# A change to a kernel

A Trainium2 kernel in raw Bass. Each change is traced through the code before it is run; then its result is given, and at the end why.

## The inputs

The reference program's inputs, by name, type and shape:

~~~text
L0_attn_a_hidden_states: float32 [2, 1024, 128]
L0_attn_a_norm_w: float32 [128]
L0_attn_a_W_in: float32 [128, 512]
L0_attn_a_conv_w: float32 [256, 1, 4]
L0_attn_a_W_x: float32 [256, 96]
L0_attn_a_W_dt: float32 [64, 256]
L0_attn_a_b_dt: float32 [256]
L0_attn_a_A_log: float32 [256, 16]
L0_attn_a_D_param: float32 [256]
L0_attn_a_W_out: float32 [256, 128]
L0_attn_b_W_query: float32 [128, 128]
L0_attn_b_W_key: float32 [128, 128]
L0_attn_b_W_value: float32 [128, 128]
L0_ffn_W1: float32 [128, 512]
L0_ffn_b1: float32 [512]
L0_ffn_quantum_phases: float32 [512]
L0_ffn_quantum_weights_real: float32 [512]
L0_ffn_quantum_weights_imag: float32 [512]
L0_ffn_W2: float32 [512, 128]
L0_ffn_b2: float32 [128]
~~~

## The kernel

This version passes the check below. Parts that the changes do not touch are left out, as marked.

~~~python
from contextlib import ExitStack
import numpy as np
import concourse.bass as bass
from concourse import mybir
ALU = mybir.AluOpType
ACT = mybir.ActivationFunctionType
AX_X = mybir.AxisListType.X
F32 = mybir.dt.float32
BF16 = mybir.dt.bfloat16
P = 128
BATCH, SEQ, D = 2, 1024, 128
TILES = SEQ // P
E, NST, RANK, KCONV = 256, 16, 64, 4
EH = E // P
F = 512
FC = F // P
CH = 512
NCH = SEQ // CH
TPC = CH // P
B_ROWS, C_ROWS, LOW_ROWS = (0, 64, 96), 32, 96
SLOTS = 4
STEPS = NST * EH
NPT = 4
# ... lines 24 to 41 left out
ALONE = (
    [("x_in", 0)] + convolved(0, 0) + [("taps", 0), ("x_out", 0, 1), ("x_out", 0, 0), ("softplus_tables", 0)]
    + [("norm_rest", 0), ("xdb", 0), ("xdb_out", 0), ("dt", 0, 0), ("dt", 0, 1), ("softplus", 0)]
    + [("b3_high", 0), ("b3_rest", 0), ("b3_mid", 0), ("b3_low", 0), ("du", 0)]
)
BESIDE = [
# ... lines 48 to 56 left out
    [("softplus", 1), ("norm", 1, 5), ("b3_rest", 1), ("turn", 3), ("x", 2, 0, 0)],
    [("du", 1), ("b3_mid", 1), ("turned", 3), ("x", 2, 0, 1)],
# ... lines 59 to 65 left out
    [("x_out", 3, 1), ("silu", 2), ("x1", 1)],
    [],
    [("xdb", 2)],
    [("xdb_out", 2), ("xdb", 3)],
    [("xdb_out", 3), ("b3_high", 2), ("dt", 2, 0), ("dt", 2, 1)],
    [("dt", 3, 0), ("b3_rest", 2)],
    [("softplus", 2), ("b3_mid", 2)],
    [("b3_low", 2)],
    [("z", 2, 0), ("z", 2, 1), ("b3_high", 3)],
    outs("z", 2) + [("z", 3, 0), ("du", 2)],
    [("z", 3, 1), ("half_turn", 0)],
    outs("z", 3) + [("half_turned", 0)],
    [],
    [],
]
HALVES = [("norm2", 0, 0), ("norm2", 0, 1), ("norm3", 0, 0), ("norm3", 0, 1), ("norm4", 0, 0), ("norm2", 1, 0),
          ("norm2", 1, 1), ("norm4", 0, 1), ("norm3", 1, 0), ("norm3", 1, 1), ("norm4", 1, 0), ("norm4", 1, 1)]
GROUPS = [h for h in HALVES if h[0] != "norm3"]
ROOTS_FIRST = 5
HT = TILES // 2
KEY = (4, 7, 10, 14, 17, 21, 24, 27)
PROJECT = 20
Y_OF_U = ((2, 3), (2, 3), (6, 9), (3, 7))
def key_tile_at(m, after):
    return KEY.index(m - after) if m - after in KEY else None
MIDWAY = {17: [("x", 3, 1, 1)], 24: [("dt", 3, 1)]}
NORM_PARTS = 3
for _p in range(NORM_PARTS):
    BESIDE[24].append(("half_norm", 0, _p))
def side_use(step):
    name, k = step[:2]
    if name == "half_turn":
        return [("half", k, 1)]
    if name in ("turn", "xdb"):
        return [(name, k, 1)]
    if name == "x_in":
        return [("x1", k, 1)]
    if name in ("z", "dt") or name == "x" and step[3] == 0:
        return [(f"{name}{step[2]}", k, 1)]
    return []
SIDE_USES = (
    sum((side_use(s) for s in TURN_FIRST + ALONE), [])
    + sum((side_use(s) for n in range(NST + 4) for s in MIDWAY.get(n, []) + BESIDE[n]), []) + [("out", 0, 1)]
    + sum((side_use(s) for n in range(NST + 4, 2 * NST) for s in MIDWAY.get(n, []) + BESIDE[n]), []) + [("out", 1, 1)]
    + [("half", 1, 1), ("half", 2, 1), ("qkv", (0, 0), 3), ("half", 3, 1), ("qkv", (0, 1), 3), ("out", 2, 1),
       ("half", 4, 1), ("half", 5, 1), ("out", 3, 1), ("half", 6, 1), ("half", 7, 1),
       ("half", 8, 1), ("qkv", (1, 0), 3), ("half", 9, 1), ("qkv", (1, 1), 3), ("half", 10, 1), ("half", 11, 1)]
# ... lines 113 to 118 stand in the diff
    for _i in range(_n):
        _bank = FIXED.get((_s, _b), SIDE + (BANK[-1] - SIDE + 1) % 3 if BANK else SIDE)
        BEFORE.append(len(BANK) - BANK[::-1].index(_bank) if _bank in BANK else 0)
        BANK.append(_bank)
    DONE[_s, _b] = len(BANK)
def build(nc, hidden, norm_w, w_in, conv_w, w_x, w_dt, b_dt, a_log, d_param, w_out,
          w_q, w_k, w_v, w1, b1, phases, q_real, q_imag, w2, b2, out):
    with ExitStack() as ctx:
        def sb(name, shape, dt=F32):
            return ctx.enter_context(nc.sbuf_tensor(name, shape, dt))
        def sem(name):
            return ctx.enter_context(nc.semaphore(name))
        x_tok = sb("x_tok", [P, BATCH * TILES, D])
# ... lines 132 to 138 stand in the diff
        w1_sb = sb("w1_sb", [P, F])
        w2_sb = sb("w2_sb", [P, FC, D])
# ... lines 141 to 157 stand in the diff
        trig = sb("trig", [P, 8, FC])
# ... lines 159 to 169 stand in the diff
        var_ln = sb("var_ln", [P, TILES])
        minus_half = sb("minus_half", [P, TILES])
        minus_one = sb("minus_one", [P, TILES])
        shift = sb("shift", [P, TILES])
        rstd = sb("rstd", [P, TILES])
        rstd2 = sb("rstd2", [P, TILES])
        one_rstd = sb("one_rstd", [P, TILES])
        minus_mean_rstd = sb("minus_mean_rstd", [P, TILES])
        u = sb("u", [P, BATCH, EH, SEQ])
        zs = sb("zs", [P, BATCH, EH, SEQ])
        delta = sb("delta", [P, BATCH, EH, SEQ])
        du = sb("du", [P, BATCH, EH, SEQ])
        xdb = sb("xdb", [P, SEQ])
        ebuf = sb("ebuf", [P, SEQ])
        sbuf_ = sb("sbuf_", [P, EH, SEQ])
        s2buf = sb("s2buf", [P, EH, SEQ])
# ... lines 186 to 192 stand in the diff
        rsum = sb("rsum", [P, 2])
        mx = sb("mx", [P, 2])
# ... lines 195 to 200 stand in the diff
        part = whole
        jbuf, sn, act_sb = as_slots(zs[:, 0, :, :]), as_slots(delta[:, 0, :, :]), as_slots(u[:, 0, :, :])
        pm = jbuf[:, :, :].rearrange("p (a s) t -> p a (s t)", a=2)
        pT = sn[:, :, :].rearrange("p (a s) (i d) -> p a (s i) d", a=2, d=P)
        vt = ebuf[:, :].rearrange("p (i d) -> p i d", d=D)
        def qT(b):
            return du[:, b, 0, :]
        def kT(b):
            return du[:, b, 1, :]
        bc_dram = nc.dram_tensor("bc_scratch", [BATCH, 2 * NST, SEQ], F32, kind="Internal").ap()
        ps = ctx.enter_context(nc.psum_tensor("ps", [P, 8, CH], F32))
        x_loaded = [sem(f"x_loaded{b}") for b in range(BATCH)]
        mamba_w_loaded = sem("mamba_w_loaded")
        x_rest_loaded = sem("x_rest_loaded")
        win_loaded = sem("win_loaded")
        wx_loaded = sem("wx_loaded")
        conv_w_loaded = sem("conv_w_loaded")
        taps_loaded = sem("taps_loaded")
        theta_loaded = sem("theta_loaded")
        sel_made = sem("sel_made")
        convolved_alone = sem("convolved_alone")
        small_w_loaded = sem("small_w_loaded")
        late_w_loaded = sem("late_w_loaded")
        consts_made = sem("consts_made")
        wproj_ready = sem("wproj_ready")
        wdt_cleared = sem("wdt_cleared")
        pool_chain = sem("pool_chain")
        act_chain = sem("act_chain")
        dve_chain = sem("dve_chain")
        win_scaled = sem("win_scaled")
        diag_ready = sem("diag_ready")
        trig_args = sem("trig_args")
        trig_done = sem("trig_done")
        a_exp = sem("a_exp")
        a_ready = sem("a_ready")
        side_filled = sem("side_filled")
        side_copied = sem("side_copied")
        xn_ready = sem("xn_ready")
        x1_ready = sem("x1_ready")
        x1_scales = sem("x1_scales")
        mamba_added = sem("mamba_added")
        var_ready = sem("var_ready")
        root_ready = sem("root_ready")
        wconv_ready = sem("wconv_ready")
        u_ready = sem("u_ready")
        z_ready = sem("z_ready")
        b3_high = sem("b3_high")
        b3_rest_ready = sem("b3_rest_ready")
        b3_mid_ready = sem("b3_mid_ready")
        b3_ready = sem("b3_ready")
        du_ready = sem("du_ready")
        c_stored = sem("c_stored")
        c_loaded = sem("c_loaded")
        dA_ready = sem("dA_ready")
        B_ready = sem("B_ready")
        dbu_ready = sem("dbu_ready")
        b_loaded = sem("b_loaded")
        pool_dbu_ready = sem("pool_dbu_ready")
        h_ready = sem("h_ready")
        prod_ready = sem("prod_ready")
        y_added = sem("y_added")
        y2_ready = sem("y2_ready")
        hid_in_psum = sem("hid_in_psum")
        part_ready = sem("part_ready")
        turns_ready = sem("turns_ready")
        whole_ready = sem("whole_ready")
        sin_ready = sem("sin_ready")
        q_ready = sem("q_ready")
        act_ready = sem("act_ready")
        act_used = sem("act_used")
        out_read = sem("out_read")
        scores_ready = sem("scores_ready")
        mx_ready = sem("mx_ready")
        negm_ready = sem("negm_ready")
        probs_ready = sem("probs_ready")
        rinv_ready = sem("rinv_ready")
        pT_in_psum = sem("pT_in_psum")
        pT_low = sem("pT_low")
        pT_high = sem("pT_high")
        attn_out = sem("attn_out")
        attn_added = sem("attn_added")
        x_final = sem("x_final")
        stored = sem("stored")
        class Chain:
            def __init__(self, eng, s):
                self.eng, self.s, self.n = eng, s, 0
            def add(self, ins):
                ins.then_inc(self.s, 1)
                self.n += 1
            def wait(self):
                self.eng.wait_ge(self.s, self.n)
            def link(self, ins):
                self.add(ins)
                self.wait()
        def is0(v):
            return isinstance(v, int) and v == 0
        x_dram = hidden.rearrange("b (t p) d -> b p t d", p=P)
        out_dram = out.rearrange("b (t p) d -> b p t d", p=P)
        def x_of(b):
            return x_tok[:, b * TILES:(b + 1) * TILES, :]
        def half_of(b, h):
            return x_of(b)[:, h * HT:(h + 1) * HT, :]
        def flat(ap):
            return ap.rearrange("p a t -> p (a t)")
        def cols(k):
            return slice(k % NCH * CH, (k % NCH + 1) * CH)
        def b3_full(k):
            return xdb[:, cols(k)]
        def xT_of(b):
            return xnT[:, b, KCONV - 1:]
        def turned_out(i):
            last = max([-1] + [j for j in range(i) if HALVES[j][2] == HALVES[i][2]])
            return DONE["half", last] if last >= 0 else DONE["turn", NCH + HALVES[i][2]]
        win_v = win_sb[:, :].rearrange("k (s p c) -> k s c p", s=2, c=EH)
        wconv_v = wconv[:, :, :].rearrange("k j (p c) -> k j c p", c=EH)
        wdt_v = wdt_sb[:, :].rearrange("k (p c) -> k c p", c=EH)
        w1_v = w1_sb[:, :].rearrange("k (p c) -> k c p", c=FC)
        convw_v = convw_sb.rearrange("q (p c k) -> q k c p", c=EH, k=KCONV)
        N_WIN, N_SMALL, N_MAMBA, N_LATE = 2, 3, 1 + RANK // NST, 9
        block = ctx.enter_context(nc.Block())
        @block.sync
        def _(sp):
            sp.dma_start(half_of(0, 0), x_dram[0][:, 0:HT, :]).then_inc(x_loaded[0], 16)
            sp.dma_start(theta[:, :], phases.rearrange("(p c) -> p c", c=FC)).then_inc(theta_loaded, 16)
            sp.dma_start(normw_sb[:, :], norm_w.rearrange("(p o) -> p o", o=1)).then_inc(win_loaded, 16)
            sp.dma_start(win_sb[:, :], w_in).then_inc(win_loaded, 16)
            sp.dma_start(convw_sb, conv_w.rearrange("e o k -> (e o k)").partition_broadcast(P)).then_inc(conv_w_loaded, 16)
            sp.dma_start(wx_sb[:, :, :], w_x.rearrange("(p c) r -> p c r", c=EH)).then_inc(wx_loaded, 16)
            sp.dma_start(a_sb[:, :, :], a_log.rearrange("(p c) n -> p c n", c=EH)).then_inc(small_w_loaded, 16)
            sp.dma_start(bdt_sb[:, :], b_dt.rearrange("(p c) -> p c", c=EH)).then_inc(small_w_loaded, 16)
            sp.dma_start(dpar_sb[:, :], d_param.rearrange("(p c) -> p c", c=EH)).then_inc(small_w_loaded, 16)
            sp.dma_start(taps[:, :, :], conv_w.rearrange("(p c) o k -> p c (o k)", c=EH)).then_inc(taps_loaded, 16)
            sp.dma_start(half_of(0, 1), x_dram[0][:, HT:, :]).then_inc(x_rest_loaded, 16)
            sp.wait_ge(wdt_cleared, 1)
            for j in range(RANK // NST):
                sp.dma_start(wdt_sb[32 * j + NST:32 * (j + 1), :], w_dt[j * NST:(j + 1) * NST, :]).then_inc(mamba_w_loaded, 16)
            sp.dma_start(wout_sb[:, :, :], w_out.rearrange("(p c) d -> p c d", c=EH)).then_inc(mamba_w_loaded, 16)
            sp.dma_start(x_of(1), x_dram[1]).then_inc(x_loaded[1], 16)
            for dst, src in ((b1_sb, b1), (wr_sb, q_real), (wi_sb, q_imag)):
                sp.dma_start(dst[:, :], src.rearrange("(p c) -> p c", c=FC)).then_inc(late_w_loaded, 16)
            sp.dma_start(b2_sb[:, :], b2.partition_broadcast(P)).then_inc(late_w_loaded, 16)
            sp.dma_start(w1_sb[:, :], w1).then_inc(late_w_loaded, 16)
            sp.dma_start(w2_sb[:, :, :], w2.rearrange("(p c) d -> p c d", c=FC)).then_inc(late_w_loaded, 16)
            for dst, src in ((wq_sb, w_q), (wk_sb, w_k), (wv_sb, w_v)):
                sp.dma_start(dst[:, :], src).then_inc(late_w_loaded, 16)
            for q in range(BATCH * NCH):
                b, c = q // NCH, q % NCH
                sp.wait_ge(side_copied, DONE["xdb", q])
                sp.dma_start(bc_dram[b, NST:, c * CH:(c + 1) * CH], xdb[C_ROWS:C_ROWS + NST, cols(q)]).then_inc(c_stored, 16)
                sp.dma_start(bc_dram[b, 0:NST, c * CH:(c + 1) * CH], xdb[0:NST, cols(q)]).then_inc(c_stored, 16)
                sp.wait_ge(c_stored, 32 * (q + 1))
# ... lines 352 to 360 stand in the diff
                    sp.dma_start(c_all[:, 2 * g:2 * g + 2, :], src).then_inc(c_loaded, 16)
                    sp.wait_ge(c_loaded, 16 * (q * NST // 2 + g + 1))
            finals = [g for g in GROUPS if g[0] == "norm4"]
            for i, (_, b, h) in enumerate(finals):
                sp.wait_ge(x_final, i + 1)
                sp.dma_start(out_dram[b][:, h * HT:(h + 1) * HT, :], half_of(b, h)).then_inc(stored, 16)
            sp.wait_ge(stored, 16 * len(finals))
        @block.gpsimd
        def _(pool):
            chain = Chain(pool, pool_chain)
            g = nc.gpsimd
            g.memset(to_whole[:, :], ROUND).then_inc(pool_chain, 1)
            chain.n += 1
            chain.link(g.memset(ident[:, :], 0.0))
            g.affine_select(out=ident[:, :], in_=ident[:, :], compare_op=ALU.not_equal, fill=1.0, base=0,
                            pattern=[[-1, P]], channel_multiplier=1).then_inc(consts_made, 1)
            chain.link(g.memset(minus_half[:, :], -0.5))
            chain.link(g.memset(minus_one[:, :], -1.0))
            g.memset(wdt_sb[:, :], 0.0).then_inc(wdt_cleared, 1)
            def selected(row):
                return ident[:, row:row + NST]
            pool.wait_ge(consts_made, 1)
            g.tensor_tensor(sel[:, :], selected(B_ROWS[0]), selected(B_ROWS[1]), ALU.add).then_inc(sel_made, 1)
            pool.wait_ge(sel_made, 1)
            g.tensor_tensor(sel[:, :], sel[:, :], selected(B_ROWS[2]), ALU.add).then_inc(sel_made, 1)
            pool.wait_ge(sel_made, 2)
            g.tensor_copy(bsel[:, :, :], sel[:, :].unsqueeze(2).to_broadcast([P, NST, P])).then_inc(consts_made, 1)
            def root(n):
                if n < ROOTS_FIRST:
                    lo, hi = ((0, HT), (HT, TILES), (0, TILES), (0, TILES), (0, TILES))[n]
                    src, dst = (var_ln, rstd) if n in (2, 4) else (var_eps, rstd2)
                else:
                    h = HALVES[n - ROOTS_FIRST][2]
                    lo, hi, src, dst = h * HT, (h + 1) * HT, var_eps, rstd
                pool.wait_ge(var_ready, n + 1)
                g.tensor_tensor(dst[:, lo:hi], src[:, lo:hi], minus_half[:, lo:hi], ALU.pow).then_inc(root_ready, 1)
            def normalise(i):
                _, b, h = HALVES[i]
                lo, hi = h * HT, (h + 1) * HT
                root(ROOTS_FIRST + i)
                pool.wait_ge(root_ready, ROOTS_FIRST + i + 1)
                chain.link(g.tensor_tensor(shift[:, lo:hi], mv[:, lo:hi, 0], rstd[:, lo:hi], ALU.mult))
                chain.link(g.tensor_tensor(shift[:, lo:hi], shift[:, lo:hi], minus_one[:, lo:hi], ALU.mult))
                pool.wait_ge(side_filled, turned_out(i))
                for t in range(lo, hi):
                    ins = g.tensor_scalar(xn[:, t, :], x_of(b)[:, t, :], rstd[:, t:t + 1], shift[:, t:t + 1], ALU.mult, ALU.add)
                ins.then_inc(xn_ready, 1)
            root(0)
            pool.wait_ge(wx_loaded, 16)
            for row in B_ROWS:
                g.tensor_copy(wproj[:, :, row:row + NST], wx_sb[:, :, RANK:RANK + NST])
            g.tensor_copy(wproj[:, :, C_ROWS:C_ROWS + NST], wx_sb[:, :, RANK + NST:])
            for j in range(RANK // NST):
                ins = g.tensor_copy(wproj[:, :, 32 * j + NST:32 * (j + 1)], wx_sb[:, :, j * NST:(j + 1) * NST])
            ins.then_inc(wproj_ready, 1)
            root(1)
            root(2)
            def products(q, i, r):
                k = i * (2 * NPT) + (q * STEPS + 2 * r)
                c_row = flat(c_all[:, bass.ds(i * NPT + r, 1), :])
                for h in range(EH):
                    if h == 0 and r % 2 == 0:
                        pool.wait_ge(c_loaded, i * 32 + (16 * (q * NST // 2 + r // 2 + 1)))
                    pool.wait_ge(h_ready, k + (h + 1))
                    if not (q == 0 and is0(i) and r < 2):
                        pool.wait_ge(y_added, k + (h + 1 - SLOTS))
                    if not isinstance(i, int):
# ... lines 428 to 438 stand in the diff
                    root(k)
                elif name == "half_norm" and args[0] == NORM_PARTS - 1:
                    normalise(k)
                elif name == "du" and k >= NCH:
                    delta_u(k)
            def delta_u(k):
                b = k // NCH
                pool.wait_ge(side_copied, DONE["dt1", k])
                g.tensor_tensor(du[:, b, :, cols(k)], delta[:, b, :, cols(k)], u[:, b, :, cols(k)], ALU.mult).then_inc(du_ready, 1)
            def beside(n):
                for st in BESIDE[n]:
                    step(*st)
            for q in range(NCH):
                for n in range(NST):
                    products(q, n // NPT, n % NPT)
                    beside(NST * q + n)
            root(ROOTS_FIRST + 1)
            normalise(2)
            normalise(3)
            for m in range(2 * NST):
                products(NCH + m // NST, m % NST // NPT, m % NPT)
                if m == 5:
                    delta_u(NCH + 1)
                if m == 23:
                    normalise(4)
                elif m == 28:
                    normalise(5)
            root(ROOTS_FIRST + 6)
            normalise(7)
            root(ROOTS_FIRST + 8)
            root(ROOTS_FIRST + 9)
            normalise(10)
            root(ROOTS_FIRST + 11)
        @block.scalar
        def _(act):
            chain = Chain(act, act_chain)
            s = nc.scalar
            def exp_tables():
                s.preload_act_table_set("natural_log_exp_and_others")
            def softplus_tables():
                s.preload_act_table_set("softplus")
            def silu_sin_tables():
                s.preload_act_table_set("silu_and_others")
            def copy_out(use, dsts, bias=None, func=None, uses=1, first=0):
                for t, dst in enumerate(dsts):
                    w = FIRST[use] + first + t
                    act.wait_ge(side_filled, w + 1)
                    src = ps[:, BANK[w], :]
                    if func is not None and bias is None:
                        s.activation(dst, src, func).then_inc(side_copied, 1)
                    elif func is not None:
                        s.activation(dst, src, func, bias=bias).then_inc(side_copied, 1)
                    else:
                        s.copy(dst, src).then_inc(side_copied, uses)
            def halves(ap):
                return [ap[:, t * CH:(t + 1) * CH] for t in range(2)]
# ... lines 495 to 497 left out
            def step(name, k, *args):
# ... lines 499 to 503 left out
                elif name in ("x_out", "z_out"):
                    h = args[0]
                    if (name, k, h) == ("x_out", 0, 1):
                        act.wait_ge(convolved_alone, KCONV)
# ... lines 508 to 538 left out
                elif name == "b3_mid" and k:
                    act.wait_ge(b3_rest_ready, k + 1)
                    s.copy(b3[B_ROWS[1]:, b, cols(k)], b3_rest[B_ROWS[1]:, :]).then_inc(b3_mid_ready, 1)
# ... lines 542 to 553 left out
            def decays(q, i, r):
                b, c = q // NCH, q % NCH
                k = i * (2 * NPT) + (q * STEPS + 2 * r)
                for h in range(EH):
                    if not (q == 0 and is0(i) and r == 0):
                        act.wait_ge(h_ready, k + (h - 1))
                    s.activation(ps[:, DA + h, :], delta[:, b, h, c * CH:(c + 1) * CH], ACT.Exp,
                                 scale=a_sb[:, h, bass.ds(i * NPT + r, 1)]).then_inc(dA_ready, 1)
                    if c == 0 and not (is0(i) and r == 0):
                        sl = (2 * r + h - 2) % SLOTS
                        s.copy(state[:, bass.ds(i * (2 * NPT) + (2 * r + h - 2), 1)], hs[:, sl, CH - 1:CH])
            def last_states(q):
                for j in range(STEPS - 2, STEPS):
                    act.wait_ge(h_ready, q * STEPS + j + 1)
                    chain.add(s.copy(state[:, j:j + 1], hs[:, j % SLOTS, CH - 1:CH]))
            def mamba_out(q):
                copy_out(("out", q), [y2[:, 0, :]])
            def ffn(groups, aside):
                units = [FC * g_ + f for g_ in groups for f in range(FC)]
                late = {0: (1, 4), 2: (1,), 6: ()}[groups[0]]
                def turns(U):
                    act.wait_ge(hid_in_psum, U + 1)
                    s.activation(turn[:, U % SLOTS, :], ps[:, UP[(U - units[0]) % 3], :], ACT.Identity, bias=b1_turns[:, U % FC:U % FC + 1],
                                 scale=TENTH_TURN).then_inc(turns_ready, 1)
                def whole_turns(U):
                    act.wait_ge(turns_ready, U + 1)
                    s.activation(whole[:, U % SLOTS, :], turn[:, U % SLOTS, :], ACT.Identity, bias=to_whole[:, :]).then_inc(whole_ready, 1)
                def sine(U):
                    act.wait_ge(part_ready, U + 1)
                    s.activation(sn[:, U % SLOTS, :], part[:, U % SLOTS, :], ACT.Sin, scale=-2 * PI_LO).then_inc(sin_ready, 1)
# ... lines 584 to 627 left out
            for q in range(NCH):
                act.wait_ge(du_ready, q + 1)
                for n in range(NST):
                    decays(q, n // NPT, n % NPT)
# ... lines 632 to 645 left out
            act.wait_ge(q_ready, 2 * FC)
            for m in range(2 * NST):
# ... lines 648 to 650 left out
                decays(q, n // NPT, n % NPT)
# ... lines 652 to 711 left out
        def _(dve):
# ... lines 713 to 719 left out
            def twice_normed(lo, hi):
                chain.wait()
                v_.tensor_scalar(var_eps[:, lo:hi], mv[:, lo:hi, 1], 1.0 + RMS_EPS, RMS_EPS * LN_EPS, ALU.mult, ALU.add).then_inc(var_ready, 1)
# ... lines 723 to 739 left out
            def normalise(b, dst, scale, lo, hi, signal, every):
                for t in range(lo, hi):
                    ins = v_.tensor_scalar(dst[:, t, :], x_of(b)[:, t, :], mv[:, t, 0:1], scale[:, t:t + 1],
                                           ALU.subtract, ALU.mult)
# ... lines 744 to 753 left out
            def norm_step(b, p):
# ... lines 755 to 759 left out
                elif p == 5:
# ... lines 761 to 764 left out
                    v_.scalar_tensor_tensor(minus_mean_rstd[:, :], mv[:, :, 0], -1.0, rstd[:, :], ALU.mult, ALU.mult).then_inc(x1_scales, 1)
# ... lines 766 to 768 left out
            def step(name, k, *args):
                b = k // NCH
                if name == "norm":
                    norm_step(k, *args)
                elif name == "taps":
                    taps_alone()
                elif name == "norm_rest":
                    norm_rest()
                elif name == "coef":
                    coefficients()
                elif name == "half_norm":
                    half_norm(k, args)
                elif name == "x1" and k:
                    dve.wait_ge(x1_scales, k + 1)
                    for t in range(TILES):
                        ins = v_.tensor_scalar(x_of(k)[:, t, :], x_of(k)[:, t, :], one_rstd[:, t:t + 1], minus_mean_rstd[:, t:t + 1],
                                               ALU.mult, ALU.add)
                    ins.then_inc(x1_ready, 1)
                elif name == "b3_high" and k == 0:
                    dve.wait_ge(side_copied, DONE["xdb", k])
                    v_.tensor_copy(b3[:, b, cols(k)], b3_full(k)).then_inc(b3_high, 1)
                elif name == "b3_mid" and k == 0:
                    dve.wait_ge(b3_rest_ready, k + 1)
                    v_.tensor_copy(b3[B_ROWS[1]:, b, cols(k)], b3_rest[B_ROWS[1]:, :]).then_inc(b3_mid_ready, 1)
                elif name == "b3_rest":
                    dve.wait_ge(b3_high, k + 1)
                    if k:
                        dve.wait_ge(b3_ready, k)
                    low = slice(B_ROWS[1], P)
                    v_.tensor_tensor(b3_rest[low, :], b3_full(k)[low, :], b3[low, b, cols(k)], ALU.subtract).then_inc(b3_rest_ready, 1)
                elif name == "b3_low":
                    dve.wait_ge(b3_mid_ready, k + 1)
                    low = b3[LOW_ROWS:, b, cols(k)]
                    v_.tensor_tensor(low, b3_rest[LOW_ROWS:, :], low, ALU.subtract).then_inc(b3_ready, 1)
                elif name == "du" and k < NCH:
                    if k:
                        dve.wait_ge(side_copied, DONE["dt1", k])
                        v_.tensor_tensor(du[:, b, :, cols(k)], delta[:, b, :, cols(k)], u[:, b, :, cols(k)], ALU.mult).then_inc(du_ready, 1)
                        return
                    for h in range(EH):
                        dve.wait_ge(side_copied, DONE[f"dt{h}", k])
                        ins = v_.tensor_tensor(du[:, b, h, cols(k)], delta[:, b, h, cols(k)], u[:, b, h, cols(k)], ALU.mult)
                    ins.then_inc(du_ready, 1)
            def beside(n):
                for st in BESIDE[n]:
                    step(*st)
            def drive(q, i, r):
                b, c = q // NCH, q % NCH
                for h in range(EH):
                    if h == 0:
# ... lines 819 to 835 stand in the diff
                    if not (q == 0 and is0(i) and r < 2):
                        dve.wait_ge(prod_ready, k + (h + 1 - SLOTS))
                    initial = 0.0 if c == 0 else state[:, bass.ds(i * (2 * NPT) + (2 * r + h), 1)]
                    v_.tensor_tensor_scan(hs[:, sl, :], ps[:, DA + h, :], dbu[:, sl, :], initial, ALU.mult, ALU.add)\
                        .then_inc(h_ready, 1)
            def first_drive(q):
                dve.wait_ge(du_ready, q + 1)
                drive(q, 0, 0)
            def scan_state(q, i, r):
                first = (q, i, r) == (0, 0, 0)
                if first:
                    scan(q, i, r)
                if not (isinstance(i, int) and i * NPT + r == NST - 1):
                    drive(q, i + (r + 1) // NPT, (r + 1) % NPT)
                if q % NCH and i * NPT + r == 1:
                    gate(q - 1)
                if not first:
                    scan(q, i, r)
            def gate(q):
                b, c = q // NCH, q % NCH
                dve.wait_ge(y_added, STEPS * (q + 1))
                dve.wait_ge(z_ready, b + 1)
                for h in range(EH):
                    v_.tensor_tensor(y2[:, h, :], ps[:, YY + h, :], zs[:, b, h, c * CH:(c + 1) * CH], ALU.mult).then_inc(y2_ready, 1)
            def add_mamba(q):
                b, c = q // NCH, q % NCH
                dve.wait_ge(x1_ready, b + 1)
                xs = flat(x_of(b)[:, TPC * c:TPC * (c + 1), :])
                if q % NCH:
                    dve.wait_ge(side_filled, DONE["out", q])
                    src = ps[:, BANK[FIRST["out", q]], :]
                else:
                    dve.wait_ge(side_copied, DONE["out", q])
                    src = y2[:, 0, :]
                v_.tensor_tensor(xs, src, xs, ALU.add).then_inc(mamba_added, 1)
                dve.wait_ge(mamba_added, q + 1)
            def half_normalise(i):
                _, b, h = HALVES[i]
                root_known(ROOTS_FIRST + i)
                dve.wait_ge(xn_ready, 2 * BATCH + i)
                dve.wait_ge(side_filled, turned_out(i))
                normalise(b, xn, rstd, h * HT, (h + 1) * HT, xn_ready, HT)
            def ffn(groups, aside):
                units = [FC * g_ + f for g_ in groups for f in range(FC)]
                def minus_part(U):
                    sl = U % SLOTS
                    dve.wait_ge(whole_ready, U + 1)
                    v_.scalar_tensor_tensor(part[:, sl, :], whole[:, sl, :], ROUND, turn[:, sl, :], ALU.subtract, ALU.subtract)\
                        .then_inc(part_ready, 1)
                def quantum(U):
                    sl, f = U % SLOTS, U % FC
                    dve.wait_ge(sin_ready, U + 1)
                    if U >= SLOTS:
                        dve.wait_ge(act_used, U - SLOTS + 1)
                    v_.scalar_tensor_tensor(act_sb[:, sl, :], sn[:, sl, :], coef[:, f:f + 1], ps[:, UP[(U - units[0]) % 3], :], ALU.mult, ALU.add)\
                        .then_inc(q_ready, 1)
                def relu(U):
                    sl, f = U % SLOTS, U % FC
                    dve.wait_ge(q_ready, U + 1)
                    v_.tensor_scalar(act_sb[:, sl, :], act_sb[:, sl, :], b1_sb[:, f:f + 1], 0.0, ALU.add, ALU.max).then_inc(act_ready, 1)
                def add_out(g_):
                    norm, b, h = GROUPS[g_]
                    dve.wait_ge(act_used, FC * (g_ + 1))
# ... lines 899 to 906 left out
                for n in range(n_units + lag):
# ... lines 908 to 919 left out
                    if n >= lag and units[n - lag] % FC == FC - 1:
                        add_out(units[n - lag] // FC)
            def row_max(J, par, bank):
# ... lines 923 to 925 left out
                v_.tensor_scalar(negm[:, par:par + 1], mx[:, par:par + 1], -QK, None, ALU.mult).then_inc(negm_ready, 1)
# ... lines 927 to 931 left out
            def add_attention(J, par, bank):
# ... lines 933 to 935 left out
                v_.scalar_tensor_tensor(xs, ps[:, bank, 0:D], rinv[:, par:par + 1], xs, ALU.mult, ALU.add).then_inc(attn_added, 1)
            v_.memset(xnT[:, :, 0:KCONV - 1], 0.0)
# ... lines 938 to 942 left out
            chain.link(v_.tensor_scalar(kk, theta[:, :], INV_2PI, ROUND, ALU.mult, ALU.add))
            chain.link(v_.tensor_scalar(kk, kk, ROUND, None, ALU.subtract))
            chain.link(v_.scalar_tensor_tensor(r, kk, -C1, theta[:, :], ALU.mult, ALU.add))
            chain.link(v_.scalar_tensor_tensor(r, kk, -C2, r, ALU.mult, ALU.add))
            chain.link(v_.scalar_tensor_tensor(rho[:, :], kk, -C3, r, ALU.mult, ALU.add))
# ... lines 948 to 950 left out
            v_.tensor_scalar(win_sb[:, :], win_sb[:, :], normw_sb[:, :], None, ALU.mult).then_inc(win_scaled, 1)
            dve.wait_ge(conv_w_loaded, 16)
            dve.wait_ge(win_scaled, 1)
            def scaled_taps(h):
                for tap in range(KCONV):
                    v_.tensor_tensor(wconv_v[:, tap, h, :], win_v[:, 0, h, :], convw_v[:, tap, h, :], ALU.mult).then_inc(wconv_ready, 1)
            scaled_taps(0)
            chain.link(v_.tensor_scalar(kk, rho[:, :], np.pi / 2, None, ALU.add))
            chain.link(v_.tensor_scalar(r, kk, np.pi, -TWO_PI, ALU.is_gt, ALU.mult))
            chain.link(v_.tensor_tensor(kk, kk, r, ALU.add))
            chain.add(v_.tensor_scalar(rho_turns[:, :], rho[:, :], INV_2PI, None, ALU.mult))
            chain.add(v_.tensor_scalar(trig[:, 0, :], rho[:, :], PI_LO, -PI_LO, ALU.min, ALU.max))
            v_.tensor_scalar(trig[:, 1, :], kk, PI_LO, -PI_LO, ALU.min, ALU.max).then_inc(trig_args, 1)
            dve.wait_ge(a_exp, 1)
            v_.tensor_scalar(a_sb[:, :, :], a_sb[:, :, :], -1.0, None, ALU.mult).then_inc(a_ready, 1)
            def taps_alone():
                dve.wait_ge(taps_loaded, 16)
                dve.wait_ge(side_filled, DONE["x1", 0])
                src, dst = ps[:, BANK[FIRST["x1", 0]], :], u[:, 0, 1, 0:CH]
                v_.tensor_scalar(dst, src, taps[:, 1, KCONV - 1:KCONV], None, ALU.mult).then_inc(convolved_alone, 1)
                for d in range(1, KCONV):
                    dve.wait_ge(convolved_alone, d)
                    v_.scalar_tensor_tensor(dst[:, d:], src[:, :CH - d], taps[:, 1, KCONV - 1 - d:KCONV - d], dst[:, d:],
                                            ALU.mult, ALU.add).then_inc(convolved_alone, 1)
            def norm_rest():
# ... lines 976 to 985 left out
                for h in range(EH):
                    v_.tensor_scalar(diag_d[:, h, :], ident[:, :], dpar_sb[:, h:h + 1], None, ALU.mult).then_inc(diag_ready, 1)
            def coefficients():
                dve.wait_ge(late_w_loaded, 16 * N_LATE)
                dve.wait_ge(trig_done, 1)
                chain.link(v_.tensor_tensor(trig[:, 6, :], trig[:, 5, :], wr_sb[:, :], ALU.mult))
                chain.link(v_.tensor_tensor(trig[:, 7, :], trig[:, 4, :], wi_sb[:, :], ALU.mult))
                chain.link(v_.tensor_tensor(trig[:, 6, :], trig[:, 6, :], trig[:, 7, :], ALU.add))
                chain.link(v_.tensor_tensor(trig[:, 6, :], trig[:, 6, :], wi_sb[:, :], ALU.mult))
                chain.link(v_.tensor_scalar(coef[:, :], trig[:, 6, :], 0.1, None, ALU.mult))
                chain.link(v_.scalar_tensor_tensor(b1_turns[:, :], b1_sb[:, :], TENTH_TURN, rho_turns[:, :], ALU.mult, ALU.add))
# ... lines 997 to 999 left out
            for q in range(NCH):
                for n in range(NST):
                    scan_state(q, n // NPT, n % NPT)
# ... lines 1003 to 1007 left out
            def aside(n, j):
                if (n, j) == (4, 1):
                    step("b3_rest", 2 * NCH - 1)
# ... lines 1011 to 1024 left out
            for m in range(2 * NST):
                q, n = NCH + m // NST, m % NST
                scan_state(q, n // NPT, n % NPT)
# ... lines 1028 to 1098 left out
        def _(pe):
# ... lines 1100 to 1112 left out
            def step(name, k, *args):
# ... lines 1114 to 1126 left out
                elif name == "x":
                    h, part = args
                    use = (f"x{h}", k)
                    if (k, h, part) == (1, 1, 0):
                        pe.wait_ge(wconv_ready, EH * KCONV)
# ... lines 1132 to 1134 left out
                    for tap in (2 * part, 2 * part + 1):
                        if k == 0 and h == 0:
                            pe.wait_ge(wconv_ready, tap + 1)
                        ins = mm(ps[:, bank, :], wconv_v[:, tap, h, :], xnT[:, b, tap + c * CH:tap + (c + 1) * CH],
                                 start=(tap == 0), stop=(tap == KCONV - 1))
# ... lines 1140 to 1167 left out
            def b_row(q, i, r):
                b, c = q // NCH, q % NCH
                if not (q == 0 and is0(i) and r == 0):
                    pe.wait_ge(dbu_ready, i * (2 * NPT) + (q * STEPS + 2 * r))
                mm(ps[:, BB, :], flat(bsel[:, bass.ds(i * NPT + r, 1), :]), b3[:, b, c * CH:(c + 1) * CH],
                   start=True, stop=True).then_inc(B_ready, 1)
            def y_sum(q, i, r):
                for h in range(EH):
                    pe.wait_ge(prod_ready, i * (2 * NPT) + (q * STEPS + 2 * r + h + 1))
                    mm(ps[:, YY + h, :], ident[:, :], prod[:, (2 * r + h) % SLOTS, :], start=is0(i) and r == 0, stop=True,
                       skip_group_check=True).then_inc(y_added, 1)
            def y_of_u(q, h):
                b, c = q // NCH, q % NCH
                mm(ps[:, YY + h, :], diag_d[:, h, :], u[:, b, h, c * CH:(c + 1) * CH], start=False, stop=True, skip_group_check=True)
            def scan_state(q, i, r):
                state_n = i * NPT + r if isinstance(i, int) else None
# ... lines 1184 to 1190 left out
                if state_n != NST - 2 and state_n != NST - 1:
                    b_row(q, i + (r + 2) // NPT, (r + 2) % NPT)
# ... lines 1193 to 1200 left out
                if state_n in Y_OF_U[q]:
                    y_of_u(q, Y_OF_U[q].index(state_n))
                if state_n != 0:
                    y_sum(q, i - (1 if r == 0 else 0), (r - 1) % NPT)
                elif q % NCH:
                    y_sum(q - 1, NST // NPT - 1, NPT - 1)
            def project_y(q):
                pe.wait_ge(y2_ready, EH * (q + 1))
                if q >= NCH:
                    pe.wait_ge(attn_added, (q - NCH + 1) * NPT)
                bank = side_bank(("out", q), 0)
                for i in range(TPC):
                    for h in range(EH):
                        ins = mm(ps[:, bank, i * D:(i + 1) * D], y2[:, h, i * P:(i + 1) * P], wout_sb[:, h, :],
                                 start=(h == 0), stop=(h == EH - 1), skip_group_check=True)
                ins.then_inc(side_filled, 1)
            def up(U, first):
                _, b, h = GROUPS[U // FC]
                if U >= 3:
                    pe.wait_ge(q_ready, U - 2)
                if U % FC == 0:
                    pe.wait_ge(side_copied, DONE["half", HALVES.index(GROUPS[U // FC])])
                mm(ps[:, UP[(U - first) % 3], :], w1_v[:, U % FC, :], xT_of(b)[:, cols(h)], start=True, stop=True).then_inc(hid_in_psum, 1)
            def ffn(groups, aside, gated=0, split=()):
                units = [FC * g_ + f for g_ in groups for f in range(FC)]
                def down(U):
                    g_, f = U // FC, U % FC
# ... lines 1228 to 1235 left out
                    for i in range(TPC):
                        ins = mm(ps[:, SUM[g_ % 2], i * D:(i + 1) * D], act_sb[:, U % SLOTS, i * P:(i + 1) * P], w2_sb[:, f, :],
                                 start=False, stop=(f == FC - 1), skip_group_check=True)
# ... lines 1239 to 1249 left out
            def qkv(b, h, q=True, k=True, v=True):
                pe.wait_ge(side_copied, DONE["half", HALVES.index(("norm3", b, h))])
# ... lines 1252 to 1262 left out
            def scores(kt, b, bank, halves=(0, 1)):
                for t in halves:
                    ins = mm(ps[:, bank + t, :], kt, qT(b)[:, t * CH:(t + 1) * CH], start=True, stop=True)
# ... lines 1266 to 1289 left out
            for q in range(NCH):
                for n in range(NST):
                    if q and n == NST - 1:
                        pe.wait_ge(late_w_loaded, 16 * N_LATE)
                        pe.wait_ge(dbu_ready, STEPS * NCH)
                        up(0, 0)
                    scan_state(q, n // NPT, n % NPT)
# ... lines 1297 to 1300 left out
            def aside(n, j):
                if (n, j) == (0, 0):
                    y_sum(NCH - 1, NST // NPT - 1, NPT - 1)
# ... lines 1304 to 1309 left out
                elif (n, j) == (8, 0):
                    pe.wait_ge(q_ready, 2 * FC - 1)
# ... lines 1312 to 1315 left out
            for m in range(2 * NST):
                q, n = NCH + m // NST, m % NST
                if m == 2 * NST - 1:
                    pe.wait_ge(dbu_ready, STEPS * NCH * BATCH)
                    up(2 * FC, 2 * FC)
# ... lines 1321 to 1324 left out
                scan_state(q, n // NPT, n % NPT)
# ... lines 1326 to 1353 left out
            def aside(n, j):
                if (n, j) == (0, 0):
                    y_sum(2 * NCH - 1, NST // NPT - 1, NPT - 1)
# ... lines 1357 to 1377 left out
            pe.wait_ge(q_ready, 6 * FC)
# ... lines 1379 to 1388 left out
            for j in range(TILES):
# ... lines 1390 to 1396 left out
                else:
                    up(6 * FC, 6 * FC)
# ... lines 1399 to 1408 left out
def kernel(**inputs):
# ... lines 1410 to 1421 left out
    return tuple(r.results[0][f"out_{i}_dram"] for i in range(len(_OUTS)))[0]
~~~

## The check

Each version is built for the chip and then run in the instruction-level simulator with its race detector on. The run must end, and the outputs must be finite and agree with the reference within bounds. A version can fail by a data race, a semaphore race, a deadlock, NaN or inf, wrong values, a read of memory that it has not written, or a refusal by the build. The simulator fills memory that was never written with NaN and refuses most reads of bytes that still belong to an earlier tile.

## Change 1, to the kernel above

~~~diff
--- before.py
+++ after.py
@@ -113,6 +113,8 @@
 )
 FIRST, DONE = {}, {}
 FIXED = {("out", 2): SIDE + 2, ("half", 4): SIDE + 2, ("half", 10): DA}
+POOL_STATES = tuple(range(NPT - 1, NST, 2))
+B_FIRST = 2
 BANK, BEFORE = [], []
 for _s, _b, _n in SIDE_USES:
     FIRST[_s, _b] = len(BANK)
@@ -132,7 +134,6 @@
         xn = sb("xn", [P, TILES, D])
         xnT = sb("xnT", [P, BATCH, KCONV - 1 + SEQ])
         win_sb = sb("win_sb", [P, 2 * E])
-        wx_sb = sb("wx_sb", [P, EH, RANK + 2 * NST])
         wproj = sb("wproj", [P, EH, P])
         wdt_sb = sb("wdt_sb", [P, E])
         wout_sb = sb("wout_sb", [P, EH, D])
@@ -141,17 +142,14 @@
         wq_sb = sb("wq_sb", [P, D])
         wk_sb = sb("wk_sb", [P, D])
         wv_sb = sb("wv_sb", [P, D])
-        normw_sb = sb("normw_sb", [P, 1])
         wconv = sb("wconv", [P, KCONV, E])
         bdt_sb = sb("bdt_sb", [P, EH])
         dpar_sb = sb("dpar_sb", [P, EH])
         a_sb = sb("a_sb", [P, EH, NST])
         b1_sb = sb("b1_sb", [P, FC])
-        theta = sb("theta", [P, FC])
         wr_sb = sb("wr_sb", [P, FC])
         wi_sb = sb("wi_sb", [P, FC])
         b2_sb = sb("b2_sb", [P, D])
-        rho = sb("rho", [P, FC])
         rho_turns = sb("rho_turns", [P, FC])
         b1_turns = sb("b1_turns", [P, FC])
         to_whole = sb("to_whole", [P, 1])
@@ -159,11 +157,8 @@
         coef = sb("coef", [P, FC])
         ident = sb("ident", [P, P])
         diag_d = sb("diag_d", [P, EH, P])
-        sel = sb("sel", [P, NST])
         bsel = sb("bsel", [P, NST, P], BF16)
         b3 = sb("b3", [P, BATCH, SEQ], BF16)
-        b3_rest = sb("b3_rest", [P, CH])
-        taps = sb("taps", [P, EH, KCONV])
         stats = sb("stats", [P, TILES, 6])
         mv = sb("mv", [P, TILES, 2])
         var_eps = sb("var_eps", [P, TILES])
@@ -186,7 +181,7 @@
         c_all = sb("c_all", [P, NST, CH])
         dbu = sb("dbu", [P, SLOTS, CH])
         hs = sb("hs", [P, SLOTS, CH])
-        b_rows = sb("b_rows", [P, NST // NPT, CH])
+        b_rows = sb("b_rows", [P, len(POOL_STATES), CH])
         prod = sb("prod", [P, SLOTS, CH])
         state = sb("state", [P, STEPS])
         y2 = sb("y2", [P, EH, CH])
@@ -195,6 +190,11 @@
         negm = sb("negm", [P, 2])
         rinv = sb("rinv", [P, 2])
         convw_sb = hs[:, 0:E * KCONV // CH, :].rearrange("p s t -> p (s t)")
+        b3_rest = y2[:, EH - 1, :]
+        wx_sb = c_all[:, NST - 1, 0:EH * (RANK + 2 * NST)].rearrange("p (c r) -> p c r", c=EH)
+        taps = c_all[:, NST - 2, 0:EH * KCONV].rearrange("p (c k) -> p c k", c=EH)
+        sel = c_all[:, NST - 3, 0:NST]
+        theta, rho, normw_sb = c_all[:, NST - 4, 0:FC], c_all[:, NST - 4, FC:2 * FC], c_all[:, NST - 4, 2 * FC:2 * FC + 1]
         def as_slots(t):
             return t.rearrange("p h (s t) -> p (h s) t", t=CH)
         turn, whole = as_slots(sbuf_[:, :, :]), as_slots(s2buf[:, :, :])
@@ -352,9 +352,12 @@
                 for g in range(NST // 2):
                     if g == (NST // 2 - 1 if q else 1):
                         if q:
-                            sp.wait_ge(pool_dbu_ready, NST // NPT * q)
-                        src = bc_dram[b, NPT - 1:NST:NPT, c * CH:(c + 1) * CH].partition_broadcast(P)
-                        sp.dma_start(b_rows[:, :, :], src).then_inc(b_loaded, 16)
+                            sp.wait_ge(pool_dbu_ready, len(POOL_STATES) * q)
+                        src = bc_dram[b, NPT - 1:NPT + 2 * B_FIRST - 2:2, c * CH:(c + 1) * CH].partition_broadcast(P)
+                        sp.dma_start(b_rows[:, 0:B_FIRST, :], src).then_inc(b_loaded, 16)
+                    if g == (NST // 2 - 1 if q else 2):
+                        src = bc_dram[b, NPT - 1 + 2 * B_FIRST:NST:2, c * CH:(c + 1) * CH].partition_broadcast(P)
+                        sp.dma_start(b_rows[:, B_FIRST:, :], src).then_inc(b_loaded, 16)
                     if q:
                         sp.wait_ge(prod_ready, STEPS * (q - 1) + 4 * (g + 1))
                     src = bc_dram[b, NST + 2 * g:NST + 2 * g + 2, c * CH:(c + 1) * CH].partition_broadcast(P)
@@ -428,11 +431,12 @@
                         pool.nop(nofuse=True)
                     sl = (2 * r + h) % SLOTS
                     g.tensor_tensor(prod[:, sl, :], hs[:, sl, :], c_row, ALU.mult).then_inc(prod_ready, 1)
-                if r == 1:
+                if i * NPT + r + 2 in POOL_STATES:
                     b, c = q // NCH, q % NCH
-                    pool.wait_ge(b_loaded, 16 * (q + 1))
+                    row = POOL_STATES.index(i * NPT + r + 2)
+                    pool.wait_ge(b_loaded, 16 * (2 * q + (1 if row < B_FIRST else 2)))
                     pool.wait_ge(du_ready, q + 1)
-                    g.tensor_tensor(dbu[:, SLOTS - 1, :], b_rows[:, i, :], du[:, b, 1, c * CH:(c + 1) * CH], ALU.mult)\
+                    g.tensor_tensor(dbu[:, SLOTS - 1, :], b_rows[:, row, :], du[:, b, 1, c * CH:(c + 1) * CH], ALU.mult)\
                         .then_inc(pool_dbu_ready, 1)
             def step(name, k, *args):
                 if name == "root":
@@ -819,17 +823,17 @@
                         dve.wait_ge(B_ready, i * NPT + (q * NST + r + 1))
                     if not (q == 0 and is0(i) and r < 2):
                         dve.wait_ge(h_ready, i * (2 * NPT) + (q * STEPS + 2 * r + h + 1 - SLOTS))
-                    if (r, h) == (NPT - 1, 1):
+                    if i * NPT + r in POOL_STATES and h == 1:
                         continue
                     v_.tensor_tensor(dbu[:, (2 * r + h) % SLOTS, :], ps[:, BB, :], du[:, b, h, c * CH:(c + 1) * CH], ALU.mult)\
-                        .then_inc(dbu_ready, EH if r == NPT - 1 else 1)
+                        .then_inc(dbu_ready, EH if i * NPT + r in POOL_STATES else 1)
             def scan(q, i, r):
                 c = q % NCH
                 k = i * (2 * NPT) + (q * STEPS + 2 * r)
                 for h in range(EH):
                     sl = (2 * r + h) % SLOTS
-                    if (r, h) == (NPT - 1, 1):
-                        dve.wait_ge(pool_dbu_ready, NST // NPT * q + i + 1)
+                    if i * NPT + r in POOL_STATES and h == 1:
+                        dve.wait_ge(pool_dbu_ready, len(POOL_STATES) * q + POOL_STATES.index(i * NPT + r) + 1)
                     else:
                         dve.wait_ge(dbu_ready, k + (h + 1))
                     dve.wait_ge(dA_ready, k + (h + 1))
~~~

### Trace

1. Hunks in order.
- Constants `POOL_STATES = tuple(range(NPT - 1, NST, 2))` = (3, 5, 7, 9, 11, 13, 15), and `B_FIRST = 2`.
- Own tensors `wx_sb`, `normw_sb`, `theta`, `rho`, `sel`, `b3_rest`, `taps` are dropped.
- `b_rows` grows from [P, 4, CH] to [P, 7, CH].
- The dropped names become views: `b3_rest` in `y2[:, 1, :]`, the rest in `c_all` rows 15, 14, 13, 12.
- SP: one `b_rows` DMA becomes two, both on `b_loaded`; the `pool_dbu_ready` wait uses 7q.
- Pool: B products for seven states a quarter, with waits on `b_loaded` and increments of `pool_dbu_ready`.
- DVE `drive`/`scan`: skips h=1 for POOL_STATES and waits on `pool_dbu_ready`.

2. Space. Every `sb` line is printed. Bytes per partition: x_tok, xn, xnT 20504; win_sb to wout_sb 5120; w1, w2, wq/wk/wv 5632; wconv 4096; small weights, trig and coef 884; ident, diag_d 1536; bsel, b3 8192; stats and norm columns 544; u, zs, delta, du 65536; xdb, ebuf, sbuf_, s2buf 24576; c_all 32768; dbu, hs, prod 24576; b_rows 14336; state 128; y2 4096; four tiny tensors 32. The total is 212556. Rounding each tensor up to 32 bytes adds 276, giving 212832. The Trainium skill's SBUF page gives about 208 KiB usable, which is 212992. It fits.

3. Shapes of the views. `c_all[:, 15, 0:192]` rearranged with c=2 is [P, 2, 96], as before. `taps` is [P, 2, 4], `sel` is [P, 16], `theta` and `rho` are [P, 4], and `normw_sb` is [P, 1]. All start at partition 0 and at 4-byte multiples. `convw_sb` is already a view made the same way. Operands are legal.

4. Can the C loads for q=0 overwrite these views too early? Rows 12, 13 arrive at g=6 and rows 14, 15 at g=7, with no `prod_ready` wait at q=0. SP first passes `sp.wait_ge(side_copied, DONE["xdb", 0])`.
- `wx_sb`: the Pool copies end in `wproj_ready`, and the xdb projection consumes `wproj`. The PE wait itself is in left-out lines.
- `sel`: the `bsel` copy precedes the `wproj` copies on Pool. Each Q7 core takes its instructions in sequence, so `wproj_ready` covers it.
- `taps`: `taps_alone` ends in `convolved_alone`, and ACT's x_out (0, 1) waits for `KCONV` of it before xdb.
- `theta`, `rho`, `normw_sb`: DVE reads them earlier in its strict FIFO than `taps_alone`.
The printed uses therefore precede xdb, and xdb precedes the loads.

5. `b3_rest` in `y2[:, 1, 64:128]`. BESIDE index 9 holds b3_rest 1, index 23 holds b3_rest 2; `gate(0)` runs at index 17.
- k=1: `drive` of quarter 1 needs B rows from b3, so b3_mid and b3_low are over before `gate(0)` writes y2.
- k=2: does `project_y(0)` still read y2? SIDE_USES places ("out", 0) before n=20, and xdb 2 is at n=20. DVE waits `b3_high` ≥ 3, which follows the xdb 2 copy and hence its PE fill. TensorE matmuls complete in program order, so the projection's reads are over if PE follows SIDE_USES order.
- k=3: `step("b3_rest", 2 * NCH - 1)` runs in aside (4, 1). `add_mamba(1)` waits `side_filled` at DONE["out", 1]. Its place relative to aside (4, 1) is in left-out lines. Group 1's first unit is U=4 and needs half 1 normalised after that addition, which fits the order but does not prove it.
No printed fault here. `mamba_out` and `add_mamba` use only `y2[:, 0, :]`.

6. `dbu` slot. Pool writes slot 3. State n odd, h=1: r=1 gives 3, r=3 gives 7 % 4 = 3, so the slot matches. After products(1) Pool writes state 3's operand. `h_ready` for state 1, h=1 has been waited for by then, so the scan reading slot 3 is done, and so is DVE's write for state 1. For n=13, state 15 follows in the same way. At the next quarter, state 1 is written by DVE after its `h_ready` wait. This use is ordered.

7. Counts. `scan` waits 7q + index + 1: q=0 state 3 → 1, state 15 → 7, q=1 state 3 → 8. Pool increments in that order. `dbu_ready` still rises by 2 a state, because a POOL_STATES state adds EH on h=0. PE's `STEPS * NCH` waits keep their meaning.

8. DMA slices. `3:6:2` gives rows 3, 5 into `b_rows[:, 0:2]`. `7:16:2` gives 7, 9, 11, 13, 15 into `b_rows[:, 2:7]`. Shapes agree. For q=1 the reload waits `pool_dbu_ready` ≥ 7, reached at n=13 of quarter 0. SP at g=6 needs `prod_ready` ≥ 28, also reached at n=13. No circular wait appears.

9. Question: do the waits on `b_loaded` identify which DMA landed? Pool: `pool.wait_ge(b_loaded, 16 * (2 * q + (1 if row < B_FIRST else 2)))`.
- q=0, state 3: wait ≥ 16. The first B DMA is issued at g=1. SP then issues the C load of g=1 and waits `c_loaded` ≥ 32. At g=2 it issues the second B DMA with `.then_inc(b_loaded, 16)`. Nothing waits for `b_loaded` in between. The skill's DMA page says completion is not FIFO per issuing engine.
- q=1, g=7: both `if` conditions hold, so the two DMAs go out back to back on one semaphore, taking 32 to 64. Pool waits ≥ 48 for rows 0, 1.
- q=2: waits 80 and 96, with the same pair back to back.
Each DMA contributes sixteen separate +1 steps. At q=1, eight from the first and eight from the second make 48 while half of `b_rows[:, 0:2]` is still in flight.

10. Does any other wait close that? At q=1 no `sp.wait_ge(c_loaded, 16 * (q * NST // 2 + g + 1))` stands between the two B loads. At q=1, Pool's `du_ready` and `c_loaded` waits ahead of its wait for 48 say nothing of these B loads. The second-part waits (32, 64, 96) count all issued increments and are sound; the first-part waits from q=1 on are not. The DMA page names this case: two in-flight DMAs on one semaphore let a wait pass before the first has landed. Elsewhere the split load of x uses its own `x_rest_loaded`, and each C load is waited for before the next is issued. The old code had one B DMA a quarter, the next gated by `pool_dbu_ready`, so its counts were unambiguous.

11. Weighing. Space, aliases, slot reuse and counts hold as far as printed; the k=3 place of `b3_rest` is only partly visible. The certain fault is `b_loaded` ≥ 16(2q+1), which increments of either of two unordered DMAs can meet, in every quarter from q=1 and possibly at q=0. The stale `b_rows` read is its consequence. The forecast is that the race detector reports the semaphore before any numeric difference appears.

Verdict before the run: it fails with a semaphore race (chance of passing: 10 in 100).

### Result

The version failed with a semaphore race.

~~~text
SemaphoreRace: Pool (I-376) waits for semaphore $146 b_loaded >= 48, which can be met by SP (I-127) (incremented it to 48) and also by SP (I-128) (incremented it to 64): on hardware the wait may pass after either.
~~~

## Trying a fix

Step 9 already found this: Pool's wait for `b_loaded` >= 48 is the q=1 wait for rows 0 and 1, and SP's I-127 (to 48) and I-128 (to 64) are the two DMAs issued back to back at g=7. A repair can give each part its own count; a second semaphore does so for every quarter.

~~~diff
--- before.py
+++ after.py
@@ -256,4 +256,5 @@
         dbu_ready = sem("dbu_ready")
         b_loaded = sem("b_loaded")
+        b_rest_loaded = sem("b_rest_loaded")
         pool_dbu_ready = sem("pool_dbu_ready")
         h_ready = sem("h_ready")
@@ -358,5 +359,5 @@
                     if g == (NST // 2 - 1 if q else 2):
                         src = bc_dram[b, NPT - 1 + 2 * B_FIRST:NST:2, c * CH:(c + 1) * CH].partition_broadcast(P)
-                        sp.dma_start(b_rows[:, B_FIRST:, :], src).then_inc(b_loaded, 16)
+                        sp.dma_start(b_rows[:, B_FIRST:, :], src).then_inc(b_rest_loaded, 16)
                     if q:
                         sp.wait_ge(prod_ready, STEPS * (q - 1) + 4 * (g + 1))
@@ -435,5 +436,5 @@
                     b, c = q // NCH, q % NCH
                     row = POOL_STATES.index(i * NPT + r + 2)
-                    pool.wait_ge(b_loaded, 16 * (2 * q + (1 if row < B_FIRST else 2)))
+                    pool.wait_ge(b_loaded if row < B_FIRST else b_rest_loaded, 16 * (q + 1))
                     pool.wait_ge(du_ready, q + 1)
                     g.tensor_tensor(dbu[:, SLOTS - 1, :], b_rows[:, row, :], du[:, b, 1, c * CH:(c + 1) * CH], ALU.mult)\
~~~

Each semaphore now gets one DMA a quarter, and the wait for 16(q + 1) counts all of it. The next increment follows `pool_dbu_ready` >= 7(q + 1), hence follows both kinds of wait. SBUF space is unchanged, and one more semaphore should fit in 256. The main risk is a fault hidden so far, likely in the aliases: `b3_rest` of k=3 against the reads of `y2`, or the views in `c_all`. A pass is more likely than not. Chance of passing: 77 in 100.

The patched version passed the check.

The run confirms that the semaphore race is gone and that no other fault which the check can see was behind it; the patched version was not run on a chip. The patch cures the fault: each count now stands for one load. Both loads stay in flight together and the seven Pool states remain, so nothing of the change is given up beyond one semaphore. The printed lines show no other place to mend.

## Why change 1 failed

A wait for a count proves a load has landed only if every increment that it does not count is ordered after the wait or after the increments it counts. By the Trainium skill's DMA page, loads from one issuing engine do not complete in FIFO order. Before the change each quarter had one B load, and `pool_dbu_ready` held back the next. A chip could be harmed: the page records stale reads from such sharing.

The trace in hindsight. The forecast was right, and step 9 decided it. A detail of step 5 is false: it heads its list with `y2[:, 1, 64:128]`, but `b3_rest` is all of `y2[:, 1, :]` and its uses slice partitions, so the touched part is `y2[64:128, 1, :]`; the ordering argument does not depend on it. The byte sum recounts to 212556, and the slices to 3, 5 and 7 through 15.

Step 10's list "(32, 64, 96)" stops before q=3, whose value is 128.

The patched version keeps the aliases, so step 5's doubt over `b3_rest` at k=3 is settled for the simulator only. The message names only a wait of q=1; it does not show whether the q=0 wait for 16, which step 9 also doubts, was at risk. The patch separates those two loads as well. Steps 4 and 5 leaned on left-out lines: the PE wait on `wproj_ready`, some BESIDE entries and the place of aside (4, 1).

To carry over. When a change splits one DMA into two on the same semaphore, check whether any wait for the first's count can be filled by the second's increments; unless the second's increments are ordered after that wait or after the first load's completion, a partial count proves nothing about which load landed.
